# Splitting of the expert weights into high and low halves, spread over the steps of the graph pipeline with separate semaphores for each matrix

A Trainium2 kernel in raw Bass, reviewed for correctness before it was run.

## The reference

~~~python
import numpy as np
import jax
import jax.numpy as jnp
def _softmax(x, axis=-1):
    return jax.nn.softmax(x, axis=axis)
def _gelu(x):
    return jax.nn.gelu(x, approximate=True)
def _silu(x):
    return jax.nn.silu(x)
def _sigmoid(x):
    return jax.nn.sigmoid(x)
def _layernorm(x, axis=-1, eps=1e-05):
    m = jnp.mean(x, axis=axis, keepdims=True)
    v = jnp.var(x, axis=axis, keepdims=True)
    return (x - m) / jnp.sqrt(v + eps)
def _scatter_add(tgt, idx, src, axis=0):
    return tgt.at[idx].add(src)
def _segment_sum(src, seg, n):
    return jax.ops.segment_sum(src, seg, n)
kernel_name = 'mk_adj_ffn_d1_adj_r2_242290'
def setup_inputs(seed: int=0):
    np.random.seed(seed)
    _w = jnp.asarray
    def _rec_inputs():
        import jax
        import jax.numpy as jnp
        _gk = jax.random.key(seed)
        x = 7.22e-05 + 1 * jax.random.normal(jax.random.fold_in(_gk, 1), (128, 128, 128), jnp.float32)
        _a = jax.random.bernoulli(jax.random.fold_in(_gk, 2), 0.03125, (128, 128, 128))
        _a = jnp.logical_or(_a, jnp.swapaxes(_a, -1, -2))
        _a = jnp.logical_or(_a, jnp.eye(128, dtype=bool))
        _af = _a.astype(jnp.float32)
        _af = _af * jax.random.uniform(jax.random.fold_in(_gk, 3), (128, 128, 128), jnp.float32, 0.05, 1)
        adj = _af
        return (x, adj)
    x, adj = _rec_inputs()
    def _L0_gnn_setup():
        import jax, jax.numpy as jnp
        import numpy as np
        B, K, H = (32, 512, 128)
        LN_EPS = 1e-05
        def layer_norm(x, gamma, beta):
            mu = jnp.mean(x, axis=-1, keepdims=True)
            var = jnp.mean(jnp.square(x - mu), axis=-1, keepdims=True)
            return (x - mu) * jax.lax.rsqrt(var + LN_EPS) * gamma + beta
        key = jax.random.key(seed)
        k1, k2, k3, k4 = jax.random.split(key, 4)
        x = jax.random.normal(k1, (B, K, H), dtype=jnp.float32)
        adj = jax.random.uniform(k2, (B, K, K), dtype=jnp.float32)
        s = 1.0 / np.sqrt(H)
        W_rel = jax.random.normal(k3, (H, H), dtype=jnp.float32) * s
        b_rel = jnp.zeros((H,), dtype=jnp.float32)
        W_root = jax.random.normal(k4, (H, H), dtype=jnp.float32) * s
        ln_gamma = jnp.ones((H,), dtype=jnp.float32)
        ln_beta = jnp.zeros((H,), dtype=jnp.float32)
        return {'x': x, 'adj': adj, 'W_rel': W_rel, 'b_rel': b_rel, 'W_root': W_root, 'ln_gamma': ln_gamma, 'ln_beta': ln_beta}
    _L0_gnn_all = _L0_gnn_setup()
    _L0_gnn_in = {k: v for k, v in _L0_gnn_all.items() if k in ('W_rel', 'b_rel', 'W_root', 'ln_gamma', 'ln_beta')}
    del _L0_gnn_all
    def _L0_ffn_setup():
        import jax, jax.numpy as jnp
        import numpy as np
        B, S, D, H, E, K = (8, 4096, 128, 512, 8, 2)
        key = jax.random.key(seed)
        ks = jax.random.split(key, 7)
        s_in = 1.0 / np.sqrt(D)
        s_hid = 1.0 / np.sqrt(H)
        return {'x': jax.random.normal(ks[0], (B, S, D), dtype=jnp.float32), 'Wg': jax.random.uniform(ks[1], (E, D), jnp.float32, -s_in, s_in), 'bg': jax.random.uniform(ks[2], (E,), jnp.float32, -s_in, s_in), 'W1': jax.random.uniform(ks[3], (E, H, D), jnp.float32, -s_in, s_in), 'b1': jax.random.uniform(ks[4], (E, H), jnp.float32, -s_in, s_in), 'W2': jax.random.uniform(ks[5], (E, D, H), jnp.float32, -s_hid, s_hid), 'b2': jax.random.uniform(ks[6], (E, D), jnp.float32, -s_hid, s_hid)}
    _L0_ffn_all = _L0_ffn_setup()
    _L0_ffn_in = {k: v for k, v in _L0_ffn_all.items() if k in ('Wg', 'bg', 'W1', 'b1', 'W2', 'b2')}
    del _L0_ffn_all
    return {'x': x, 'adj': adj, 'L0_gnn_W_rel': _L0_gnn_in['W_rel'], 'L0_gnn_b_rel': _L0_gnn_in['b_rel'], 'L0_gnn_W_root': _L0_gnn_in['W_root'], 'L0_gnn_ln_gamma': _L0_gnn_in['ln_gamma'], 'L0_gnn_ln_beta': _L0_gnn_in['ln_beta'], 'L0_ffn_Wg': _L0_ffn_in['Wg'], 'L0_ffn_bg': _L0_ffn_in['bg'], 'L0_ffn_W1': _L0_ffn_in['W1'], 'L0_ffn_b1': _L0_ffn_in['b1'], 'L0_ffn_W2': _L0_ffn_in['W2'], 'L0_ffn_b2': _L0_ffn_in['b2']}
def reference(x, adj, L0_gnn_W_rel, L0_gnn_b_rel, L0_gnn_W_root, L0_gnn_ln_gamma, L0_gnn_ln_beta, L0_ffn_Wg, L0_ffn_bg, L0_ffn_W1, L0_ffn_b1, L0_ffn_W2, L0_ffn_b2):
    import jax
    import jax.numpy as jnp
    def _L0_gnn_ref(x, adj, W_rel, b_rel, W_root, ln_gamma, ln_beta):
        import jax, jax.numpy as jnp
        import numpy as np
        B, K, H = (32, 512, 128)
        LN_EPS = 1e-05
        def layer_norm(x, gamma, beta):
            mu = jnp.mean(x, axis=-1, keepdims=True)
            var = jnp.mean(jnp.square(x - mu), axis=-1, keepdims=True)
            return (x - mu) * jax.lax.rsqrt(var + LN_EPS) * gamma + beta
        h = layer_norm(x, ln_gamma, ln_beta)
        agg = jnp.einsum('bij,bjh->bih', adj, h)
        conv = jnp.einsum('bkh,ho->bko', agg, W_rel) + b_rel + jnp.einsum('bkh,ho->bko', h, W_root)
        return x + jax.nn.relu(conv)
    def _L0_ffn_ref(x, Wg, bg, W1, b1, W2, b2):
        import jax, jax.numpy as jnp
        import numpy as np
        B, S, D, H, E, K = (8, 4096, 128, 512, 8, 2)
        gate_scores = jnp.einsum('bsd,ed->bse', x, Wg) + bg
        topk_scores, topk_idx = jax.lax.top_k(gate_scores, K)
        topk_probs = jax.nn.softmax(topk_scores, axis=-1)
        combine = jnp.sum(topk_probs[..., None] * jax.nn.one_hot(topk_idx, E, dtype=x.dtype), axis=-2)
        out = jnp.zeros_like(x)
        for e in range(E):
            h = jax.nn.relu(jnp.einsum('bsd,hd->bsh', x, W1[e]) + b1[e])
            y = jnp.einsum('bsh,dh->bsd', h, W2[e]) + b2[e]
            out = out + combine[..., e:e + 1] * y
        return out
    x = x + _L0_gnn_ref(_layernorm(x, axis=-1), adj, L0_gnn_W_rel, L0_gnn_b_rel, L0_gnn_W_root, L0_gnn_ln_gamma, L0_gnn_ln_beta)
    x = x + _L0_ffn_ref(_layernorm(x, axis=-1), L0_ffn_Wg, L0_ffn_bg, L0_ffn_W1, L0_ffn_b1, L0_ffn_W2, L0_ffn_b2)
    return x
_drawn_inputs = setup_inputs
def setup_inputs(seed=0):
    import zlib
    import numpy as np
    out = dict(_drawn_inputs(seed))
    spreads = {'L0_gnn_b_rel': (0.0, 0.268), 'L0_gnn_ln_gamma': (1.0, 0.2), 'L0_gnn_ln_beta': (0.0, 0.1)}
    factors = {'L0_ffn_bg': 3.484, 'L0_ffn_b1': 8.0, 'L0_ffn_b2': 7.536}
    for name, (base, spread) in spreads.items():
        noise = np.random.default_rng([zlib.crc32(name.encode()), seed]).standard_normal(out[name].shape)
        drawn = base * np.exp(spread * noise) if base else spread * noise
        out[name] = jnp.asarray(drawn.astype(out[name].dtype))
    for name, factor in factors.items():
        out[name] = (out[name] * factor).astype(out[name].dtype)
    return out
~~~

## The kernel before

This version passed the check below.

Parts that the change does not touch are left out, as marked.

~~~python
from contextlib import ExitStack
import concourse.bass as bass
from concourse import mybir
F32 = mybir.dt.float32
F32R = mybir.dt.float32r
BF16 = mybir.dt.bfloat16
I32 = mybir.dt.int32
U32 = mybir.dt.uint32
ALU = mybir.AluOpType
ACT = mybir.ActivationFunctionType
X = mybir.AxisListType.X
EPS = 1e-5
SPARE = 512
def build_gnn_moe(nc, x, adj, w_rel, b_rel, w_root, gamma, beta, w_gate, b_gate, w1, b1, w2, b2, out):
    P = 128
    GRAPHS = x.shape[0]
    T = GRAPHS * P
    GB = 4
    GROUPS = GRAPHS // GB
    E = w_gate.shape[1]
    TOP = 2
    H = w1.shape[2]
    HC = H // P
    SLOT = 512
    SB = SLOT // P
    SLOTS = TOP * T // SLOT + E - 1
    CAP = T + SLOT
    ROWS = E * CAP + SLOT
    META_ID, META_GAP, META_FIRST = P, P + 1, P + 2
    ROW = P + 3
    W1C, W2C = 2 * H + HC, 2 * H + 1
    TILES = T // SLOT
    routed = nc.dram_tensor("routed_rows", [ROWS, ROW], F32).ap()
    w1_split = nc.dram_tensor("w1_split", [E, P, W1C], F32).ap()
    w2_split = nc.dram_tensor("w2_split", [E, P, W2C], F32).ap()
# ... lines 36 to 38 left out
    with ExitStack() as ctx:
        def sb(name, shape, dt=F32):
            return ctx.enter_context(nc.sbuf_tensor(name, shape, dt))
        def sem(name):
            return ctx.enter_context(nc.semaphore(name))
        bank = [ctx.enter_context(nc.psum_tensor(f"bank{i}", [P, 512], F32)) for i in range(8)]
# ... lines 45 to 106 left out
        place_i = sb("place_i", [P, 4, GB, TOP], I32)
        w_raw = sb("w_raw", [P, 2, E, H])
        b1_raw = sb("b1_raw", [P, E, HC])
        b2_raw = sb("b2_raw", [P, E, 1])
        w1_sp = sb("w1_sp", [P, W1C])
        w2_sp = sb("w2_sp", [P, W2C])
        length = sb("length", [P, E])
        over = sb("over", [P, E, TILES])
        tiles = sb("tiles", [P, E])
        upto = sb("upto", [P, E])
        tri_t = sb("tri_t", [P, E, E])
        past = sb("past", [P, SLOTS, E])
        pasted = sb("pasted", [P, SLOTS, E])
        s_exp = sb("s_exp", [P, SLOTS])
        s_start = sb("s_start", [P, SLOTS])
        s_row = sb("s_row", [P, SLOTS])
        s_live = sb("s_live", [P, SLOTS])
        s_new = sb("s_new", [P, SLOTS])
        ends_f = sb("ends_f", [P, E])
        ends = sb("ends", [P, E], I32)
        table = sb("table", [P, SLOTS + 2, 8], I32)
        xin = sb("xin", [P, 4, SB, ROW])
        w1_s = [sb(f"w1_s{i}", [P, W1C], F32R) for i in range(2)]
        w2_s = [sb(f"w2_s{i}", [P, W2C], F32R) for i in range(2)]
        x_hi = [sb(f"x_hi{i}", [P, SLOT], F32R) for i in range(2)]
        x_lo = [sb(f"x_lo{i}", [P, SLOT], F32R) for i in range(2)]
        h_s = sb("h_s", [P, HC, SLOT])
        h_hi = [[sb(f"h_hi{i}{c}", [P, SLOT], F32R) for c in range(HC)] for i in range(2)]
        h_lo = [[sb(f"h_lo{i}{c}", [P, SLOT], F32R) for c in range(HC)] for i in range(2)]
        yT_s = sb("yT_s", [P, 2, SLOT])
        y_s = sb("y_s", [P, 2, SB, P])
        row_id = sb("row_id", [P, 4, SB], I32)
        gaps = sb("gaps", [P, 4, SB, 2])
        powers = sb("powers", [P, 4, SB, 2])
        denom = sb("denom", [P, SB])
        inverse = sb("inverse", [P, SB])
        weight = sb("weight", [P, 4, SB])
        params_loaded = sem("params_loaded")
        b_rel_loaded = sem("b_rel_loaded")
        waits_passed = sem("waits_passed")
        pool_step = sem("pool_step")
        consts_ready = sem("consts_ready")
        split_ready = sem("split_ready")
        bias_ready = sem("bias_ready")
        rows_picked = sem("rows_picked")
        dve_step = sem("dve_step")
        raw_loaded = sem("raw_loaded")
        w_high = sem("w_high")
        w_split = sem("w_split")
        w_stored = sem("w_stored")
        x_loaded = [sem(f"x_loaded{i}") for i in range(2)]
        adj_loaded = [sem(f"adj_loaded{i}") for i in range(2)]
        xstat_done = sem("xstat_done")
        xmv_done = sem("xmv_done")
        xvar_done = sem("xvar_done")
        xroot_done = sem("xroot_done")
        xinv_done = sem("xinv_done")
        xscale_done = sem("xscale_done")
        n_ready = sem("n_ready")
        xl_ready = sem("xl_ready")
        nT_done = sem("nT_done")
        adjT_done = sem("adjT_done")
        hT_ready = sem("hT_ready")
        adjT_ready = sem("adjT_ready")
        rel_done = sem("rel_done")
        rel_ready = sem("rel_ready")
        conv_done = sem("conv_done")
        x1_ready = sem("x1_ready")
        x1_stored = [sem(f"x1_stored{i}") for i in range(2)]
        ystat_done = sem("ystat_done")
        ymv_done = sem("ymv_done")
        yvar_done = sem("yvar_done")
        yroot_done = sem("yroot_done")
        yinv_done = sem("yinv_done")
        yscale_done = sem("yscale_done")
        y_ready = sem("y_ready")
        yT_done = sem("yT_done")
        yT_ready = sem("yT_ready")
        gate_done = sem("gate_done")
        score_ready = sem("score_ready")
        top_ready = sem("top_ready")
        gap_ready = sem("gap_ready")
        which_ready = sem("which_ready")
        hot_ready = sem("hot_ready")
        mask_ready = sem("mask_ready")
        added_ready = sem("added_ready")
        seen_ready = sem("seen_ready")
        rank_done = sem("rank_done")
        place_ready = sem("place_ready")
        placed_ready = sem("placed_ready")
# ... lines 197 to 223 left out
        N_PARAMS = 6
        def at_least(eng, s, value):
            if isinstance(value, int) and value <= 0:
                return
            eng.wait_ge(s, value)
        def apart(eng):
            eng.sem_inc(waits_passed, 1)
        def num(t, c):
            return 4 * t + c
        def uses(t, c, ring):
            return t * (4 // ring) + c // ring + 1
        def pipeline(eng, step, first_full, n, lag_end):
            rounds = (n - first_full) // 4
# ... lines 237 to 243 left out
        def runs(t, c, lag, n):
            i = 4 * t + c if isinstance(t, int) else None
            return i is None or 0 <= i - lag < n
        A_FULL, A_LAG = 5, 3
        B_FULL, B_LAG = 4, 2
        B_LAST = SLOTS - 1
        def run_a(eng, step):
            pipeline(eng, step, A_FULL, GROUPS - 1, 1 + A_LAG)
        def run_b(eng, step):
            pipeline(eng, step, B_FULL, B_LAST, 1 + B_LAG)
        block = ctx.enter_context(nc.Block())
        @block.sync
        def _(sp):
            def load(t, c):
                g, p = num(t, c), c % 2
                at_least(sp, xl_ready, g - 1)
                at_least(sp, n_ready, g - 1)
                sp.dma_start(x_in[:, p, :, :], x_g[g]).then_inc(x_loaded[p], 16)
                at_least(sp, adjT_done, g - 1)
                sp.dma_start(adj_in[:, p, :, :], adj_g[g]).then_inc(adj_loaded[p], 16)
            def store(t, c):
                g, p = num(t, c), c % 2
                sp.wait_ge(x1_ready, g + 1)
                sp.dma_start(out_g[g], x1_s[:, p, :, :]).then_inc(x1_stored[p], 16)
            def load_params(*pairs):
                for dst, src in pairs:
                    sp.dma_start(dst, src).then_inc(params_loaded, 16)
            sp.dma_start(x_in[:, 0, :, :], x_g[0]).then_inc(x_loaded[0], 16)
            sp.dma_start(b_rel_s[:, :], b_rel.partition_broadcast(P)).then_inc(b_rel_loaded, 16)
            load_params((gamma_s[:, :], gamma), (beta_s[:, :], beta), (w_rel_s[:, :], w_rel), (w_root_s[:, :], w_root))
            sp.dma_start(adj_in[:, 0, :, :], adj_g[0]).then_inc(adj_loaded[0], 16)
            load_params((b_gate_s[:, :], b_gate.partition_broadcast(P)))
            sp.wait_ge(consts_ready, 1)
            sp.dma_start(w_gate_s[:, 0:E], w_gate).then_inc(params_loaded, 16)
            half = E // 2
            raw_parts = [(w_raw[:, n, h:h + half, :], w[h:h + half].rearrange("e p c -> p e c"))
                         for n, w in enumerate((w1, w2)) for h in (0, half)]
            raw_parts += [(b1_raw[:, :, :], b1), (b2_raw[:, :, 0], b2)]
            def load_weights(parts):
                for dst, src in parts:
                    sp.dma_start(dst, src).then_inc(raw_loaded, 16)
            def store_weights(e):
                sp.wait_ge(w_split, e + 1)
                for both, split in ((w1_sp, w1_split), (w2_sp, w2_split)):
                    dst = split[e] if isinstance(e, int) else split[bass.ds(e, 1)].rearrange("a p c -> p (a c)")
                    sp.dma_start(dst, both[:, :]).then_inc(w_stored, 16)
            def step(t, c):
                if runs(t, c, -1, GROUPS):
                    load(t, c + 1)
                if runs(t, c, 1, GROUPS):
                    store(t, c - 1)
                if isinstance(t, int) and c < 3:
                    load_weights(raw_parts[2 * c:2 * c + 2])
                if not isinstance(t, int) and c == 6:
                    store_weights(t)
            pipeline(sp, step, 3, GROUPS - 1, 2)
            store_weights(E - 1)
            sp.wait_ge(ends_ready, 1)
            BOUNDED = "part P's arithmetic keeps each value in the bounds that the shapes give"
            _, list_ends = nc.values_load_multi_w_load_instructions(
                ends[0:1, :], engines=[mybir.EngineType.SP], min_val=0, max_val=ROWS - SLOT, skip_runtime_bounds_check_because=BOUNDED)
            for end in list_ends:
                dst = routed[bass.ds(end, SLOT), :].rearrange("(j p) d -> p j d", p=P)
                sp.dma_start(dst, fill[:, :, :]).then_inc(fill_stored, 16)
            sp.dma_start(routed[E * CAP:ROWS, :].rearrange("(j p) d -> p j d", p=P),
                         fill[:, :, :]).then_inc(fill_stored, 16)
            sp.dma_start(out[T:T + SPARE, :].rearrange("(j p) d -> p j d", p=P),
                         fill[:, :, 0:P]).then_inc(fill_stored, 16)
            sp.wait_ge(fill_stored, 16 * (E + 2))
            for r in range(4):
                sp.wait_ge(scattered[r], 128 * (GROUPS // 4))
            sp.wait_ge(w_stored, 32 * E)
            for p in range(2):
                sp.wait_ge(x1_stored[p], 16 * (GROUPS // 2))
            sp.wait_ge(table_ready, 1)
            def step_b(t, c):
                s = num(t, c)
                at = slice(s + 2, s + 3) if isinstance(s, int) else bass.ds(s + 2, 1)
                _, (row, e1, new1, e2, new2) = nc.values_load_multi_w_load_instructions(
                    table[0:1, at, 0:5].rearrange("p a c -> p (a c)"), engines=[mybir.EngineType.SP], min_val=0, max_val=ROWS - SLOT,
                    skip_runtime_bounds_check_because=BOUNDED)
                e1, e2 = (nc.s_assert_within(e, 0, E - 1, skip_runtime_bounds_check_because=BOUNDED) for e in (e1, e2))
                new1, new2 = (nc.s_assert_within(n, 0, 1, skip_runtime_bounds_check_because=BOUNDED) for n in (new1, new2))
                if runs(t, c, -2, SLOTS):
                    r = (c + 2) % 4
                    at_least(sp, xT_done, s - 1)
                    at_least(sp, gaps_ready, s - 1)
                    src = routed[bass.ds(row, SLOT), :].rearrange("(j p) d -> p j d", p=P)
                    sp.dma_start(xin[:, r, :, :], src).then_inc(xin_loaded[r], 16)
                if runs(t, c, -1, SLOTS):
                    p = (c + 1) % 2
                    at_least(sp, h_ready, HC * s)
                    sp.dma_start(w1_s[p][:, :].bitcast(F32), w1_split[bass.ds(e1, 1), :, :].rearrange("a p c -> p (a c)"),
                                 cond=new1).then_inc(w1_loaded[p], 16)
                if runs(t, c, 0, SLOTS):
                    p = c % 2
                    at_least(sp, yslotT_ready, s - 1)
                    sp.dma_start(w2_s[p][:, :].bitcast(F32), w2_split[bass.ds(e2, 1), :, :].rearrange("a p c -> p (a c)"),
                                 cond=new2).then_inc(w2_loaded[p], 16)
            step_b(0, -2)
            step_b(0, -1)
            pipeline(sp, step_b, 3, SLOTS - 2, 2)
            sp.wait_ge(added[0], 64 * ((SLOTS + 1) // 2))
            sp.wait_ge(added[1], 64 * (SLOTS // 2))
        @block.gpsimd
        def _(pool):
            nc.gpsimd.memset(w_gate_s[:, :], 0.0).then_inc(consts_ready, 1)
            nc.gpsimd.memset(ident[:, :], 0.0).then_inc(pool_step, 1)
            nc.gpsimd.memset(ones_bf[:, :], 1.0).then_inc(pool_step, 1)
            nc.gpsimd.memset(fill[:, :, :], 0.0).then_inc(pool_step, 1)
            pool.wait_ge(pool_step, 3)
            nc.gpsimd.affine_select(out=ident[:, :], in_=ident[:, :], compare_op=ALU.not_equal, fill=1.0,
# ... lines 356 to 363 left out
            made = 8
            for dst, n, pattern in ((expert_f[:, :], E, [[1, E]]), (base_f[:, :], E, [[CAP, E]]),
                                    (tile_f[:, :], TILES, [[SLOT, TILES]]), (slot_f[:, :], SLOTS, [[1, SLOTS]]),
                                    (order_f[:, :, :].rearrange("p e f -> p (e f)"), E * E, [[1, E], [-1, E]])):
                nc.gpsimd.iota(count_i[:, 0:n], pattern=pattern, base=0, channel_multiplier=0).then_inc(pool_step, 1)
                made += 1
                pool.wait_ge(pool_step, made)
                nc.gpsimd.tensor_copy(dst, count_i[:, 0:n]).then_inc(pool_step, 1)
                made += 1
                pool.wait_ge(pool_step, made)
# ... lines 374 to 377 left out
            def step(t, c):
                if runs(t, c, 3, GROUPS):
                    g, r = num(t, c - 3), (c - 3) % 4
                    pool.wait_ge(meta_ready, g + 1)
                    apart(pool)
                    for b in range(GB):
                        for k in range(TOP):
                            pool.indirect_dma_start(
                                out=routed, out_offset=bass.IndirectOffsetOnAxis(ap=place_i[:, r, b, k:k + 1], axis=0),
                                in_=rows_s[:, r, b, :], in_offset=None).then_inc(scattered[r], 16)
            run_a(pool, step)
            def step_b(t, c):
                if runs(t, c, 2, SLOTS):
                    s, p, r = num(t, c - 2), (c - 2) % 2, (c - 2) % 4
                    pool.wait_ge(y_weighted, s + 1)
                    pool.wait_ge(gaps_ready, s + 1)
                    at_least(pool, added[1 - p], 64 * uses(t, c - 3, 2) if c >= 3 or not isinstance(t, int) else 0)
                    apart(pool)
                    for j in range(SB):
                        pool.indirect_dma_start(
                            out=out, out_offset=bass.IndirectOffsetOnAxis(
                                ap=row_id[:, r, j:j + 1], axis=0),
                            in_=y_s[:, p, j, :], in_offset=None, compute_op=ALU.add,
# ... lines 401 to 403 left out
        def _(act):
# ... lines 405 to 407 left out
            def step(t, c):
                if runs(t, c, 0, GROUPS):
                    g, p = num(t, c), c % 2
                    act.wait_ge(nT_done, g + 1)
                    at_least(act, rel_done, g - 1)
                    at_least(act, conv_done, g - 1)
                    nc.scalar.activation(hT[:, p, :, :], ps_nT[:, :].rearrange("p (b t) -> p b t", b=GB),
                                         ACT.Identity, bias=beta_s[:, 0:1], scale=gamma_s[:, 0:1]).then_inc(hT_ready, 1)
                if runs(t, c, 2, GROUPS):
                    g, p = num(t, c - 2), (c - 2) % 2
                    act.wait_ge(yT_done, g + 1)
                    at_least(act, gate_done, g - 1)
                    nc.scalar.activation(yT[:, p, :, :], ps_yT[:, :].rearrange("p (b t) -> p b t", b=GB),
                                         ACT.Copy).then_inc(yT_ready, 1)
                if runs(t, c, 0, GROUPS):
                    g, p = num(t, c), c % 2
                    act.wait_ge(adjT_done, g + 1)
# ... lines 425 to 427 left out
                    nc.scalar.activation(rel_s[:, p, :, :], ps_rel[:, :].rearrange("p (b t) -> p b t", b=GB),
                                         ACT.Copy).then_inc(rel_ready, 1)
                if runs(t, c, 1, GROUPS):
                    act.wait_ge(yvar_done, num(t, c - 1) + 1)
                    nc.scalar.activation(yroot[:, :], yvar[:, :], ACT.Sqrt).then_inc(yroot_done, 1)
                if runs(t, c, 0, GROUPS):
                    g, p = num(t, c), c % 2
                    act.wait_ge(xscale_done, g + 1)
                    act.wait_ge(x_loaded[p], 16 * uses(t, c, 2))
                    at_least(act, x1_ready, g - 1)
                    for b in range(GB):
                        last = nc.scalar.activation(xl_s[:, p, b, :], x_in[:, p, b, :], ACT.Identity,
                                                    bias=xscale[:, 1, b:b + 1], scale=xscale[:, 0, b:b + 1])
                    last.then_inc(xl_ready, 1)
                if runs(t, c, -1, GROUPS):
                    x_root(t, c + 1)
                if runs(t, c, 1, GROUPS):
                    g, p, r = num(t, c - 1), (c - 1) % 2, (c - 1) % 4
                    act.wait_ge(yscale_done, g + 1)
                    if not isinstance(g, int) or g >= 4:
                        at_least(act, scattered[r], 128 * (uses(t, c - 1, 4) - 1))
                    for b in range(GB):
                        last = nc.scalar.activation(rows_s[:, r, b, 0:P], x1_s[:, p, b, :], ACT.Identity,
                                                    bias=yshift[:, b:b + 1], scale=yr[:, b:b + 1])
                    last.then_inc(y_ready, 1)
            x_root(0, 0)
            act.wait_ge(params_loaded, 16 * N_PARAMS)
            run_a(act, step)
            def step_b(t, c):
                s = num(t, c)
                if runs(t, c, 0, SLOTS):
                    p = c % 2
                    for hc in range(HC):
                        act.wait_ge(h_done, HC * s + hc + 1)
                        at_least(act, hlo_ready, HC * (s - 1) + hc + 1)
                        nc.scalar.activation(h_s[:, hc, :], ps_h[hc][:, :], ACT.Relu,
                                             bias=w1_s[p][:, 2 * H + hc:2 * H + hc + 1].bitcast(F32)).then_inc(h_ready, 1)
                    x_powers(t, c)
                if runs(t, c, -1, SLOTS):
                    x_high(t, c + 1)
                if runs(t, c, 2, SLOTS):
                    s2, p, r = num(t, c - 2), (c - 2) % 2, (c - 2) % 4
                    act.wait_ge(back_done, s2 + 1)
                    act.wait_ge(weight_ready, s2 + 1)
                    if not isinstance(s2, int) or s2 >= 2:
                        at_least(act, added[p], 64 * (uses(t, c - 2, 2) - 1))
                    for j in range(SB):
# ... lines 475 to 490 left out
        def _(dve):
# ... lines 492 to 515 left out
            def stage1(t, c):
# ... lines 517 to 525 left out
                for b in range(GB):
                    last = nc.vector.tensor_scalar(n_s[:, p, b, :], x_in[:, p, b, :], xmv[:, b, 0:1], xr[:, 1, b:b + 1],
                                                   ALU.subtract, ALU.mult)
                last.then_inc(n_ready, 1)
            def stage2_x1(t, c):
                g, p = num(t, c), c % 2
                dve.wait_ge(conv_done, g + 1)
                dve.wait_ge(xl_ready, g + 1)
                if not isinstance(g, int) or g >= 2:
                    at_least(dve, x1_stored[p], 16 * (uses(t, c, 2) - 1))
                at_least(dve, y_ready, g - 1)
# ... lines 537 to 574 left out
            def stage3_which(t, c):
# ... lines 576 to 580 left out
                last.then_inc(which_ready, 1)
                nc.vector.tensor_tensor(gap[:, p, :], top8[:, :, 1], top8[:, :, 0], ALU.subtract).then_inc(gap_ready, 1)
            def stage3_float(t, c):
                g, p = num(t, c), c % 2
# ... lines 585 to 613 left out
                nc.vector.tensor_tensor(placed[:, :, :, :], hot[:, p, :, :, :],
                                        place[:, :, :].unsqueeze(2).to_broadcast([P, GB, TOP, E]), ALU.mult).then_inc(placed_ready, 1)
            def stage4_meta(t, c):
                g, p, r = num(t, c), c % 2, c % 4
                dve.wait_ge(gap_ready, g + 1)
                dve.wait_ge(y_ready, g + 1)
                nc.vector.tensor_copy(rows_s[:, r, :, META_GAP], gap[:, p, :])
                nc.vector.tensor_copy(rows_s[:, r, :, META_FIRST], which_f[:, p, :, 0])
                ids_g = ids[:, GB * g:GB * g + GB] if isinstance(g, int) else ids[:, bass.ds(GB * g, GB)]
                nc.vector.tensor_copy(rows_s[:, r, :, META_ID].bitcast(I32), ids_g)
                dve.wait_ge(placed_ready, g + 1)
                nc.vector.tensor_reduce(place_f[:, :, :], placed[:, :, :, :], X, ALU.add).then_inc(placef_ready, 1)
            def stage4_int(t, c):
                g, r = num(t, c), c % 4
                dve.wait_ge(placef_ready, g + 1)
                nc.vector.tensor_copy(place_i[:, r, :, :], place_f[:, :, :]).then_inc(meta_ready, 1)
            stage1_stats(0, 0)
            stage1_aggr(0, 0)
            stage1_var(0, 0)
            dve.wait_ge(b_rel_loaded, 16)
            link(nc.vector.tensor_copy(b_part[:, 0, :], b_rel_s[:, :]))
            link(nc.vector.tensor_tensor(b_rest[:, 0, :], b_rel_s[:, :], b_part[:, 0, :], ALU.subtract))
            link(nc.vector.tensor_copy(b_part[:, 1, :], b_rest[:, 0, :]))
            link(nc.vector.tensor_tensor(b_rest[:, 1, :], b_rest[:, 0, :], b_part[:, 1, :], ALU.subtract))
            nc.vector.tensor_copy(b_part[:, 2, :], b_rest[:, 1, :]).then_inc(split_ready, 1)
            nc.vector.memset(seen[:, 0, :], 0.0).then_inc(seen_ready, 1)
            dve.wait_ge(rows_picked, 3)
            link(nc.vector.tensor_tensor(b_sum[:, :], b_row[:, 0, :], b_row[:, 1, :], ALU.add))
            link(nc.vector.tensor_tensor(b_sum[:, :], b_sum[:, :], b_row[:, 2, :], ALU.add))
            nc.vector.tensor_copy(b_rel3[:, :, :], b_sum[:, :].unsqueeze(1).to_broadcast([P, GB, P])).then_inc(bias_ready, 1)
            dve.wait_ge(params_loaded, 16 * N_PARAMS)
            ORDER = ((stage1, 0), (stage4_place, 3), (stage2_x1, 1), (stage4_pick, 3), (stage2_stats, 1), (stage4_meta, 3),
                     (stage2_aggr, 1), (stage4_int, 3), (stage1_stats, -1), (stage2_var, 1), (stage1_aggr, -1),
                     (stage3_score, 2), (stage1_var, -1), (stage3_top, 2), (stage3_which, 2), (stage2_root, 1),
                     (stage3_float, 2), (stage2_shift, 1), (stage3_hot, 2), (stage3_mask, 2), (stage3_add, 2),
                     (stage3_seen, 2))
            def step(t, c):
                for part, lag in ORDER:
                    if runs(t, c, lag, GROUPS):
                        part(t, c - lag)
                if isinstance(t, int) and c == A_FULL - 1:
                    split_weights(0)
                if isinstance(t, int) and c == GROUPS - 1:
                    split_weights(E - 1)
                if not isinstance(t, int) and c == A_FULL + 3:
                    split_weights(t + 1)
            def split_weights(e):
                dve.wait_ge(raw_loaded, 16 * 6)
                at_least(dve, w_stored, 32 * e)
                halves = []
                for both, bias in ((w1_sp, b1_raw), (w2_sp, b2_raw)):
                    raw = bias[:, e, :] if isinstance(e, int) else bias[:, bass.ds(e, 1), :].rearrange("p a c -> p (a c)")
                    nc.vector.tensor_copy(both[:, 2 * H:], raw)
                for n, both in enumerate((w1_sp, w2_sp)):
                    one = e if isinstance(e, int) else bass.ds(e, 1)
                    raw = w_raw[:, n, one, :] if isinstance(e, int) else w_raw[:, n, one, :].rearrange("p a c -> p (a c)")
                    halves.append((both, raw))
                    nc.vector.tensor_copy(both[:, 0:H].bitcast(F32R), raw).then_inc(w_high, 1)
                dve.wait_ge(w_high, 2 * (e + 1))
                for both, raw in halves:
                    last = nc.vector.tensor_tensor(both[:, H:2 * H].bitcast(F32R), raw, both[:, 0:H], ALU.subtract)
                last.then_inc(w_split, 1)
            run_a(dve, step)
            dve.wait_ge(lengths_done, 1)
            link(nc.vector.tensor_copy(length[:, :], ps_rank[:, 0:E]))
            link(nc.vector.tensor_tensor(ends_f[:, :], length[:, :], base_f[:, :], ALU.add))
            nc.vector.tensor_copy(ends[:, :], ends_f[:, :]).then_inc(ends_ready, 1)
            link(nc.vector.tensor_tensor(over[:, :, :], length[:, :].unsqueeze(2).to_broadcast([P, E, TILES]),
                                         tile_f[:, :].unsqueeze(1).to_broadcast([P, E, TILES]), ALU.is_gt))
            link(nc.vector.tensor_reduce(tiles[:, :], over[:, :, :], X, ALU.add))
            link(nc.vector.tensor_scalar(tri_t[:, :, :], order_f[:, :, :], 0.0, None, ALU.is_ge))
            link(nc.vector.tensor_tensor(tri_t[:, :, :], tri_t[:, :, :], tiles[:, :].unsqueeze(1).to_broadcast([P, E, E]), ALU.mult))
            link(nc.vector.tensor_reduce(upto[:, :], tri_t[:, :, :], X, ALU.add))
            link(nc.vector.tensor_tensor(past[:, :, :], slot_f[:, :].unsqueeze(2).to_broadcast([P, SLOTS, E]),
                                         upto[:, :].unsqueeze(1).to_broadcast([P, SLOTS, E]), ALU.is_ge))
            link(nc.vector.tensor_reduce(s_exp[:, :], past[:, :, :], X, ALU.add))
            link(nc.vector.tensor_tensor(pasted[:, :, :], past[:, :, :], tiles[:, :].unsqueeze(1).to_broadcast([P, SLOTS, E]), ALU.mult))
            link(nc.vector.tensor_reduce(s_start[:, :], pasted[:, :, :], X, ALU.add))
            link(nc.vector.tensor_scalar(s_live[:, :], s_exp[:, :], float(E), float(SLOT), ALU.is_lt, ALU.mult))
            link(nc.vector.tensor_tensor(s_row[:, :], slot_f[:, :], s_start[:, :], ALU.subtract))
            link(nc.vector.tensor_tensor(s_row[:, :], s_row[:, :], s_live[:, :], ALU.mult))
            link(nc.vector.scalar_tensor_tensor(out=s_row[:, :], in0=s_exp[:, :], scalar=float(CAP), in1=s_row[:, :],
                                                op0=ALU.mult, op1=ALU.add))
            link(nc.vector.tensor_scalar(s_exp[:, :], s_exp[:, :], float(E - 1), None, ALU.min))
            nc.vector.memset(s_new[:, 0:2], 1.0)
            link(nc.vector.tensor_tensor(s_new[:, 2:SLOTS], s_exp[:, 2:SLOTS], s_exp[:, 0:SLOTS - 2], ALU.not_equal))
            link(nc.vector.memset(table[:, :, :], 0))
            nc.vector.tensor_copy(table[:, 0:SLOTS, 0], s_row[:, :])
            nc.vector.tensor_copy(table[:, 1:SLOTS + 1, 1], s_exp[:, :])
            nc.vector.tensor_copy(table[:, 1:SLOTS + 1, 2], s_new[:, :])
            nc.vector.tensor_copy(table[:, 2:SLOTS + 2, 3], s_exp[:, :])
            nc.vector.tensor_copy(table[:, 2:SLOTS + 2, 4], s_new[:, :]).then_inc(table_ready, 1)
            def x_low(t, c):
                s, p = num(t, c), c % 2
                dve.wait_ge(xhi_ready, s + 1)
                at_least(dve, h_done, HC * (s - 1))
                nc.vector.tensor_tensor(x_lo[p][:, :], ps_xT[:, :], x_hi[p][:, :].bitcast(F32), ALU.subtract).then_inc(xlo_ready, 1)
                r = c % 4
                dve.wait_ge(xin_loaded[r], 16 * uses(t, c, 4))
                if not isinstance(s, int) or s >= 4:
                    at_least(dve, added[p], 64 * (uses(t, c, 2) - 2))
                nc.vector.tensor_copy(row_id[:, r, :], xin[:, r, :, META_ID].bitcast(I32))
                nc.vector.tensor_copy(gaps[:, r, :, 0], xin[:, r, :, META_GAP])
                own = s_exp[:, s:s + 1] if isinstance(s, int) else s_exp[:, bass.ds(s, 1)]
                nc.vector.scalar_tensor_tensor(out=gaps[:, r, :, 1], in0=xin[:, r, :, META_FIRST], scalar=own, in1=xin[:, r, :, META_GAP],
                                               op0=ALU.not_equal, op1=ALU.mult).then_inc(gaps_ready, 1)
            def step_b(t, c):
# ... lines 721 to 726 left out
                if runs(t, c, 0, SLOTS):
                    s, p = num(t, c), c % 2
                    for hc in range(HC):
# ... lines 730 to 732 left out
                        nc.vector.tensor_tensor(h_lo[p][hc][:, :], h_s[:, hc, :], h_hi[p][hc][:, :].bitcast(F32),
                                                ALU.subtract).then_inc(hlo_ready, 1)
                        if hc == HC - 2 and runs(t, c, -1, SLOTS):
                            x_low(t, c + 1)
                if runs(t, c, 0, SLOTS):
# ... lines 738 to 748 left out
        def _(pe):
# ... lines 750 to 752 left out
            def blk(bank_, b):
                return bank_[:, b * P:(b + 1) * P]
            def step(t, c):
                if runs(t, c, 3, GROUPS):
                    g, p, r = num(t, c - 3), (c - 3) % 2, (c - 3) % 4
                    pe.wait_ge(mask_ready, g + 1)
# ... lines 759 to 765 left out
                    nc.tensor.matmul(rank, ones_bf[:, :], seen[:, r, :].unsqueeze(1).to_broadcast([P, GB, E]),
                                     start=False, stop=True).then_inc(rank_done, 1)
                if runs(t, c, 0, GROUPS):
                    g, p = num(t, c), c % 2
                    pe.wait_ge(n_ready, g + 1)
# ... lines 771 to 778 left out
                    last.then_inc(adjT_done, 1)
                if runs(t, c, 2, GROUPS):
                    g, r = num(t, c - 2), (c - 2) % 4
                    pe.wait_ge(y_ready, g + 1)
# ... lines 783 to 785 left out
                    last.then_inc(yT_done, 1)
                if runs(t, c, 0, GROUPS):
                    g, p = num(t, c), c % 2
                    pe.wait_ge(hT_ready, g + 1)
# ... lines 790 to 792 left out
                    last.then_inc(rel_done, 1)
                if runs(t, c, 2, GROUPS):
                    g, p = num(t, c - 2), (c - 2) % 2
                    pe.wait_ge(yT_ready, g + 1)
# ... lines 797 to 799 left out
                    last.then_inc(gate_done, 1)
                if runs(t, c, 0, GROUPS):
                    g, p = num(t, c), c % 2
                    at_least(pe, x1_ready, g - 1)
                    nc.tensor.matmul(ps_conv[p][:, :], ones_bf[:, :], b_rel3[:, :, :].rearrange("p b t -> p (b t)"), start=True, stop=False)
                    for b in range(GB):
                        nc.tensor.matmul(blk(ps_conv[p], b), hT[:, p, b, :], w_root_s[:, :], start=False, stop=False)
                if runs(t, c, 0, GROUPS):
                    g, p = num(t, c), c % 2
                    pe.wait_ge(rel_ready, g + 1)
# ... lines 810 to 813 left out
            run_a(pe, step)
            pe.wait_ge(seen_ready, GROUPS + 1)
            pe.wait_ge(place_ready, GROUPS)
            nc.tensor.matmul(ps_rank[:, 0:E], ones_bf[:, :], seen[:, GROUPS % 4, :], start=True, stop=True).then_inc(lengths_done, 1)
            def x_turn(t, c):
                s, r = num(t, c), c % 4
# ... lines 820 to 824 left out
            def step_b(t, c):
                if runs(t, c, 0, SLOTS):
# ... lines 827 to 829 left out
                    for hc in range(HC):
                        at_least(pe, h_ready, HC * (s - 1) + hc + 1)
                        high = w1_s[p][:, hc * P:(hc + 1) * P]
                        low = w1_s[p][:, H + hc * P:H + (hc + 1) * P]
                        nc.tensor.matmul(ps_h[hc][:, :], high, x_hi[p][:, :], start=True, stop=False)
                        nc.tensor.matmul(ps_h[hc][:, :], high, x_lo[p][:, :], start=False, stop=False)
                        nc.tensor.matmul(ps_h[hc][:, :], low, x_hi[p][:, :], start=False, stop=True).then_inc(h_done, 1)
                if runs(t, c, 2, SLOTS):
                    s, p = num(t, c - 2), (c - 2) % 2
# ... lines 839 to 845 left out
                if runs(t, c, 1, SLOTS):
# ... lines 847 to 849 left out
                    for hc in range(HC):
                        pe.wait_ge(hlo_ready, HC * s + hc + 1)
                        high = w2_s[p][:, hc * P:(hc + 1) * P]
                        low = w2_s[p][:, H + hc * P:H + (hc + 1) * P]
                        nc.tensor.matmul(ps_y[:, :], high, h_hi[p][hc][:, :], start=hc == 0, stop=False)
                        nc.tensor.matmul(ps_y[:, :], high, h_lo[p][hc][:, :], start=False, stop=False)
                        last = nc.tensor.matmul(ps_y[:, :], low, h_hi[p][hc][:, :], start=False, stop=hc == HC - 1)
                    last.then_inc(yslot_done, 1)
            x_turn(0, 0)
            run_b(pe, step_b)
def kernel(x, adj, L0_gnn_W_rel, L0_gnn_b_rel, L0_gnn_W_root, L0_gnn_ln_gamma, L0_gnn_ln_beta,
# ... lines 861 to 884 left out
    for name, a in laid.items():
        a = np.ascontiguousarray(a)
        arrays[f"in_{name}"] = a
        args.append(nc.dram_tensor(f"in_{name}", a.shape, mybir.dt.from_np(a.dtype), kind="ExternalInput").ap())
    tokens = graphs * nodes
    out = nc.dram_tensor("out_rows", [tokens + SPARE, d], F32, kind="ExternalOutput").ap()
    build_gnn_moe(nc, *args, out)
    r = run_bass_kernel_spmd(nc, [arrays], core_ids=[0])
    return np.reshape(r.results[0]["out_rows"][:tokens], (graphs, nodes, d))
~~~

## The change

For each expert, the vector engine splits W1 and W2 into a rounded high half and a remainder, and SP stores both to DRAM for the later expert phase. Until now all of an expert's split work fell at the end of one pipeline step. The change cuts it into four parts (W1 high, W1 low, W2 high, W2 low) and gives one part to each of the four steps of a loop trip, so that no step of the trip carries the whole load. `w_split` and `w_stored` become one semaphore per matrix, so W1 and W2 can be split and stored independently.

~~~diff
--- before.py
+++ after.py
@@ -151,10 +151,10 @@
         rows_picked = sem("rows_picked")
         dve_step = sem("dve_step")
         raw_loaded = sem("raw_loaded")
         w_high = sem("w_high")
-        w_split = sem("w_split")
-        w_stored = sem("w_stored")
+        w_split = [sem(f"w{i + 1}_is_split") for i in range(2)]
+        w_stored = [sem(f"w{i + 1}_stored") for i in range(2)]
         x_loaded = [sem(f"x_loaded{i}") for i in range(2)]
         adj_loaded = [sem(f"adj_loaded{i}") for i in range(2)]
         xstat_done = sem("xstat_done")
         xmv_done = sem("xmv_done")
@@ -282,12 +282,12 @@
             def load_weights(parts):
                 for dst, src in parts:
                     sp.dma_start(dst, src).then_inc(raw_loaded, 16)
             def store_weights(e):
-                sp.wait_ge(w_split, e + 1)
-                for both, split in ((w1_sp, w1_split), (w2_sp, w2_split)):
+                for n, (both, split) in enumerate(((w1_sp, w1_split), (w2_sp, w2_split))):
+                    sp.wait_ge(w_split[n], e + 1)
                     dst = split[e] if isinstance(e, int) else split[bass.ds(e, 1)].rearrange("a p c -> p (a c)")
-                    sp.dma_start(dst, both[:, :]).then_inc(w_stored, 16)
+                    sp.dma_start(dst, both[:, :]).then_inc(w_stored[n], 16)
             def step(t, c):
                 if runs(t, c, -1, GROUPS):
                     load(t, c + 1)
                 if runs(t, c, 1, GROUPS):
@@ -311,9 +311,10 @@
                          fill[:, :, 0:P]).then_inc(fill_stored, 16)
             sp.wait_ge(fill_stored, 16 * (E + 2))
             for r in range(4):
                 sp.wait_ge(scattered[r], 128 * (GROUPS // 4))
-            sp.wait_ge(w_stored, 32 * E)
+            for n in range(2):
+                sp.wait_ge(w_stored[n], 16 * E)
             for p in range(2):
                 sp.wait_ge(x1_stored[p], 16 * (GROUPS // 2))
             sp.wait_ge(table_ready, 1)
             def step_b(t, c):
@@ -650,30 +651,29 @@
             def step(t, c):
                 for part, lag in ORDER:
                     if runs(t, c, lag, GROUPS):
                         part(t, c - lag)
-                if isinstance(t, int) and c == A_FULL - 1:
-                    split_weights(0)
-                if isinstance(t, int) and c == GROUPS - 1:
-                    split_weights(E - 1)
-                if not isinstance(t, int) and c == A_FULL + 3:
-                    split_weights(t + 1)
-            def split_weights(e):
-                dve.wait_ge(raw_loaded, 16 * 6)
-                at_least(dve, w_stored, 32 * e)
-                halves = []
-                for both, bias in ((w1_sp, b1_raw), (w2_sp, b2_raw)):
-                    raw = bias[:, e, :] if isinstance(e, int) else bias[:, bass.ds(e, 1), :].rearrange("p a c -> p (a c)")
-                    nc.vector.tensor_copy(both[:, 2 * H:], raw)
-                for n, both in enumerate((w1_sp, w2_sp)):
-                    one = e if isinstance(e, int) else bass.ds(e, 1)
-                    raw = w_raw[:, n, one, :] if isinstance(e, int) else w_raw[:, n, one, :].rearrange("p a c -> p (a c)")
-                    halves.append((both, raw))
+                if not isinstance(t, int):
+                    split_weights(t + 1, c - A_FULL)
+                elif c == A_FULL - 1:
+                    for part in range(4):
+                        split_weights(0, part)
+                elif c >= GROUPS - 1:
+                    split_weights(E - 1, c - (GROUPS - 1))
+            def split_weights(e, part):
+                def of(whole):
+                    return whole[:, e, :] if isinstance(e, int) else whole[:, bass.ds(e, 1), :].rearrange("p a c -> p (a c)")
+                n, low = divmod(part, 2)
+                both = (w1_sp, w2_sp)[n]
+                raw = of(w_raw[:, n, :, :])
+                if low:
+                    dve.wait_ge(w_high, 2 * e + n + 1)
+                    nc.vector.tensor_tensor(both[:, H:2 * H].bitcast(F32R), raw, both[:, 0:H], ALU.subtract).then_inc(w_split[n], 1)
+                else:
+                    dve.wait_ge(raw_loaded, 16 * 6)
+                    at_least(dve, w_stored[n], 16 * e)
+                    nc.vector.tensor_copy(both[:, 2 * H:], of((b1_raw, b2_raw)[n]))
                     nc.vector.tensor_copy(both[:, 0:H].bitcast(F32R), raw).then_inc(w_high, 1)
-                dve.wait_ge(w_high, 2 * (e + 1))
-                for both, raw in halves:
-                    last = nc.vector.tensor_tensor(both[:, H:2 * H].bitcast(F32R), raw, both[:, 0:H], ALU.subtract)
-                last.then_inc(w_split, 1)
             run_a(dve, step)
             dve.wait_ge(lengths_done, 1)
             link(nc.vector.tensor_copy(length[:, :], ps_rank[:, 0:E]))
             link(nc.vector.tensor_tensor(ends_f[:, :], length[:, :], base_f[:, :], ALU.add))
~~~

## The check

The check is the build for the chip, then a run in the instruction-level simulator with its race detector on. The run must end, and the outputs must be finite and agree with the reference within bounds. The ways it can end:

A. it passes
B. a data race: two accesses to the same memory (SBUF, PSUM or DRAM) that nothing orders, a PSUM bank conflict among them
C. a semaphore race: a wait that different increments can meet, or an increment or clear that is not ordered with a wait and can change what the wait sees
D. deadlock or hang: instructions wait on each other for ever, whether the build finds the cycle, the simulator stops, or the run times out
E. NaN or inf turns up in an output or on the way
F. wrong values: finite, but they differ from the reference by more than the check allows
G. a read of memory that was never written or still holds another tile's data, or an access out of bounds
H. the build refuses the kernel: no space, an operand or instruction that the hardware rules do not allow, or a check of the builder such as low-precision accumulation
I. the chip stops the program with an error

## The review, before the run

The body of `pipeline` is not shown. Its shape follows from the calls: a prologue with `t = 0` and c below `first_full`, a loop whose c covers four values from `first_full`, then an epilogue with absolute c up to `n + lag_end - 1`. GROUPS = 32 and E = 8. On DVE the loop has (31-5)//4 = 6 trips with c = 5..8, and the epilogue has c = 29..34. On SP it has 7 trips with c = 3..6.

**Coverage of the parts.** Expert 0 is split at c = 4 with all four parts. Experts 1..6 come from `split_weights(t + 1, c - A_FULL)` with parts 0..3. Expert 7 comes from c = 31..34, again parts 0..3. No part is missed, and `divmod` never gives n = 2.

**Counts.** `w_high` gets two increments per expert, in the order W1 then W2, so the wait on `2 * e + n + 1` names the right copy. Each `w_split[n]` gets one increment per expert, against `e + 1`. Each `w_stored[n]` gets 16 per expert and ends at 128, which matches `16 * E`. These are safe.

**Data.** `w1_sp` is rewritten only after `at_least(dve, w_stored[n], 16 * e)`. SP reads it only after `w_split[n]`. The bias copy precedes the signalling instruction on DVE, as before. The slices through `of` keep the old shapes, and the F32R bitcasts and arithmetic are unchanged. The two extra semaphores are few against the 256 on the core, of which some are reserved.

**Cross-engine order of the new waits.** This is the place that deserves the least trust. The wait for the previous store used to stand at the end of DVE step 4t+8. For W1 it now stands at the end of step 4t+5, three steps earlier, and SP's program has not moved.

In DVE trip t at c = 5, part 0 of expert t+1 waits for `w_stored[0]` >= 16(t+1). That needs the W1 stores of experts 0..t.

SP issues expert t's store under `if not isinstance(t, int) and c == 6`. In that same step, and before it, SP runs `store(t, c - 1)`. That is group 4t+5, behind `sp.wait_ge(x1_ready, g + 1)`, so SP needs `x1_ready` >= 4t+6.

`(stage2_x1, 1)` in `ORDER` has lag 1, so DVE produces x1 of group 4t+5 in step 4t+6. At the end of step 4t+5 the last x1 made is that of group 4t+4, and `x1_ready` stands at 4t+5.

With t = 0:
- DVE finishes the stages of step 5, so `x1_ready` = 5.
- DVE then enters `split_weights(1, 0)` and waits for `w_stored[0]` >= 16. The value is 0.
- SP, in trip 0 at c = 6, can get past `load(0, 7)`: it needs `xl_ready`, `n_ready` and `adjT_done` >= 6, all concerning group 5, which its consumers handle in step 5.
- SP stops at `store(0, 5)`, waiting for `x1_ready` >= 6.
- `store_weights(0)` is the next thing in SP's stream. `w_split[0]` has been 1 since the prologue, but SP cannot reach it.

Each engine runs its own stream in order, as the Trainium skill's "Trainium Architecture — The Big Picture" describes, so neither wait can be passed over. No other engine increments `w_stored`, and stage2_x1 is DVE work. The cycle is closed: DVE waits for SP's W1 store, and SP waits for DVE's next x1.

The old position was safe because DVE had passed step 4t+6 before waiting. Parts 2 and 3, at c = 7 and 8, would still be safe. The epilogue is safe too: at c = 31 DVE needs expert 6's store, which SP issues after x1 of group 29, made in DVE step 30. Only part 0 in the loop closes the cycle, on its first trip. SP's `store_weights` could move earlier in the trip, or part 0 to a step after c = 5.

A race ahead of this point is unlikely, since every reuse of `w1_sp` and `w2_sp` is guarded.

Chances: A 3%, B 1%, C 1%, D 93%, E 0%, F 1%, G 0%, H 1%, I 0%.

Forecast: D.

## The result

The version deadlocked.

~~~text
DeadlockException: Deadlock detected!
simulate(): machine quiescent with 5 timeline(s) still parked — deadlock:
  core 0 I-1528: parked on SemWait { wait: SyncWait { sync_type: semaphore, id: 127, ant_name: Some("nT_done"), wait_mode: sem_ge_reg, wait_value: None, wait_reg: Some("Activation_tmp_1512") }, receive_overhead_ns: 4 }
  core 0 I-154: parked on SemWait { wait: SyncWait { sync_type: semaphore, id: 134, ant_name: Some("x1_ready"), wait_mode: sem_ge_reg, wait_value: None, wait_reg: Some("SP_tmp_131") }, receive_overhead_ns: 0 }
  core 0 I-4095: parked on SemWait { wait: SyncWait { sync_type: semaphore, id: 125, ant_name: Some("n_ready"), wait_mode: sem_ge_reg, wait_value: None, wait_reg: Some("PE_tmp_4092") }, receive_overhead_ns: 12 }
  core 0 I-5152: parked on SemWait { wait: SyncWait { sync_type: semaphore, id: 113, ant_name: Some("w1_stored"), wait_mode: sem_ge_reg, wait_value: None, wait_reg: Some("DVE_tmp_2569") }, receive_overhead_ns: 11 }
  core 0 I-907: parked on SemWait { wait: SyncWait { sync_type: semaphore, id: 159, ant_name: Some("meta_ready"), wait_mode: sem_ge_reg, wait_value: None, wait_reg: Some("Pool_tmp_904") }, receive_overhead_ns: 8 }
  Core 0: DVE waits for SP, SP waits for DVE.
  The program has branches, so an instruction said to be still to come may never run.
  Core 0: DVE is stuck at I-5152 (FusedRegOps, just before kernel.py:674): w1_stored (Sem113) is 0 and must be >= 16. SP I-162 (DMACopy, kernel.py:289) would add 16, but comes 3 instructions after I-154, where SP is stuck; 1 more instruction would add to it.
  Core 0: SP is stuck at I-154 (DMACopy, kernel.py:267): x1_ready (Sem134) is 5 and must be >= 6. DVE I-2472 (TensorScalarPtr, kernel.py:538) adds 1 on each pass of its loop, and DVE is stuck in that loop at I-5152; 7 more instructions would add to it.
  Core 0: ACT is stuck at I-1528 (EventSemaphore, just before kernel.py:415): nT_done (Sem127) is 6 and must be >= 7. PE I-4039 (Matmult, kernel.py:773) adds 1 on each pass of its loop, and PE is stuck in that loop at I-4095; 6 more instructions would add to it.
  Core 0: PE is stuck at I-4095 (EventSemaphore, just before kernel.py:773): n_ready (Sem125) is 6 and must be >= 7. DVE I-2457 (TensorScalarPtr, kernel.py:528) adds 1 on each pass of its loop, and DVE is stuck in that loop at I-5152; 6 more instructions would add to it.
[cut]
~~~

## The repair

A later version passed the same check. Against the failing version:

~~~diff
--- before.py
+++ after.py
@@ -276,34 +276,35 @@
             sp.wait_ge(consts_ready, 1)
             sp.dma_start(w_gate_s[:, 0:E], w_gate).then_inc(params_loaded, 16)
             half = E // 2
             raw_parts = [(w_raw[:, n, h:h + half, :], w[h:h + half].rearrange("e p c -> p e c"))
                          for n, w in enumerate((w1, w2)) for h in (0, half)]
             raw_parts += [(b1_raw[:, :, :], b1), (b2_raw[:, :, 0], b2)]
             def load_weights(parts):
                 for dst, src in parts:
                     sp.dma_start(dst, src).then_inc(raw_loaded, 16)
-            def store_weights(e):
-                for n, (both, split) in enumerate(((w1_sp, w1_split), (w2_sp, w2_split))):
-                    sp.wait_ge(w_split[n], e + 1)
-                    dst = split[e] if isinstance(e, int) else split[bass.ds(e, 1)].rearrange("a p c -> p (a c)")
-                    sp.dma_start(dst, both[:, :]).then_inc(w_stored[n], 16)
+            def store_weights(e, n):
+                both, split = ((w1_sp, w1_split), (w2_sp, w2_split))[n]
+                sp.wait_ge(w_split[n], e + 1)
+                dst = split[e] if isinstance(e, int) else split[bass.ds(e, 1)].rearrange("a p c -> p (a c)")
+                sp.dma_start(dst, both[:, :]).then_inc(w_stored[n], 16)
             def step(t, c):
                 if runs(t, c, -1, GROUPS):
                     load(t, c + 1)
                 if runs(t, c, 1, GROUPS):
                     store(t, c - 1)
                 if isinstance(t, int) and c < 3:
                     load_weights(raw_parts[2 * c:2 * c + 2])
-                if not isinstance(t, int) and c == 6:
-                    store_weights(t)
+                if not isinstance(t, int) and c in (4, 6):
+                    store_weights(t, (c - 4) // 2)
             pipeline(sp, step, 3, GROUPS - 1, 2)
-            store_weights(E - 1)
+            for n in range(2):
+                store_weights(E - 1, n)
             sp.wait_ge(ends_ready, 1)
             BOUNDED = "part P's arithmetic keeps each value in the bounds that the shapes give"
             _, list_ends = nc.values_load_multi_w_load_instructions(
                 ends[0:1, :], engines=[mybir.EngineType.SP], min_val=0, max_val=ROWS - SLOT, skip_runtime_bounds_check_because=BOUNDED)
             for end in list_ends:
                 dst = routed[bass.ds(end, SLOT), :].rearrange("(j p) d -> p j d", p=P)
                 sp.dma_start(dst, fill[:, :, :]).then_inc(fill_stored, 16)
             sp.dma_start(routed[E * CAP:ROWS, :].rearrange("(j p) d -> p j d", p=P),
                          fill[:, :, :]).then_inc(fill_stored, 16)
~~~

## Why

The fault is a wait that moved on one engine while the step that satisfies it stayed where it was on another.

In the version before, DVE split expert t+1 at `c == A_FULL + 3`, the end of step 4t+8. The change gives one part to each loop step with `split_weights(t + 1, c - A_FULL)`. Part 0, the high half of W1, now falls at the end of step 4t+5. It waits with `at_least(dve, w_stored[n], 16 * e)`, which for e = t+1 needs the W1 stores of experts 0 to t. SP still issues expert t's store at `c == 6` of its own trip, that is in step 4t+6.

Code order on the two engines:
- SP, step 4t+6: first `load(t, c + 1)`, then `store(t, c - 1)` with `sp.wait_ge(x1_ready, g + 1)` for g = 4t+5, and only then `store_weights(t)`.
- DVE: part 0 ends step 4t+5. `stage2_x1`, which has lag 1 in `ORDER`, makes x1 of group 4t+5 in step 4t+6, after part 0.

So the store that DVE waits for stands behind SP's wait, and the x1 that SP waits for stands behind DVE's wait.

The numbers of the message place this in the first trip, t = 0:
- "w1_stored (Sem113) is 0 and must be >= 16" is `16 * e` with e = 1, so DVE is in part 0 of expert 1, at c = 5.
- "x1_ready (Sem134) is 5 and must be >= 6" is g + 1 with g = 5, so SP is at c = 6. Steps 0 to 5 of DVE made x1 of groups 0 to 4, hence the 5.
- SP I-162 would add the 16, "but comes 3 instructions after I-154, where SP is stuck".
- The tool sums it up: "DVE waits for SP, SP waits for DVE."

PE and ACT are followers. PE wants `n_ready` >= 7 for group 6, which DVE makes in step 6, and ACT wants `nT_done` >= 7, which PE makes. Pool is parked on `meta_ready`, a DVE signal. Its value is not printed and its line of explanation is cut away, so that it merely follows is a reading of the code.

The repair's decisive line is `if not isinstance(t, int) and c in (4, 6):` with `store_weights(t, (c - 4) // 2)`. W1 is now stored at c = 4. There the newest store that SP has had to get past is that of group 4t+3, so it needs `x1_ready` >= 4t+4, which DVE reaches in step 4t+4, before part 0 in step 4t+5. `w_split[0]` >= t+1 is met too: at the end of step 4 for expert 0, and by step 4t+2 for later experts. W2 stays at c = 6. Its part 2 waits at the end of DVE step 4t+7, after x1 of group 4t+5 was made in step 4t+6, so it closes no cycle.

Giving `store_weights` the argument `n` is what lets W1 move without W2. The loop `for n in range(2):` after the pipeline only keeps both stores of the last expert. Nothing was loosened: every wait on `w_split` and `w_stored` remains, so the repair cures the order and does not hide it. The waits `w_high`, the count `16 * E` and the arithmetic of the split had no part in the fault.

The body of `pipeline` is left out. The trip ranges are inferred from its calls, and the semaphore values agree with them. Moving part 0 to a DVE step after c = 5 should also break the cycle (not run).

## On a chip

The harm would be real: the cycle lies in the program's own semaphore waits, so on a chip DVE and SP would stop in the first loop trip and the run would end in a timeout (not run). This rests on the code and on the Trainium skill's "Debugging Trainium Hangs", which names an unsatisfiable set of semaphore waits as a cause of kernel hangs.

## The review in hindsight

The review was right in both cause and letter. The deciding step was to notice that the wait for W1's store "now stands at the end of step 4t+5, three steps earlier, and SP's program has not moved", and then to read what SP does before `store_weights` in the same step.

Working it out for t = 0 gave the values that the tool later printed: `x1_ready` at 5 with 6 needed, and `w_stored[0]` at 0 with 16 needed. The review also cleared the matching counts first, so the balance of increments and waits did not pass for proof of order.

Its claim that parts 2 and 3 "would still be safe" is borne out by the repair, which leaves W2's store at c = 6 and passes. Its first suggested cure, moving SP's store earlier in the trip, is the one the repair uses, for W1 only. No real flaw stands out.

## What to carry to other kernels

When work is spread over pipeline steps, a wait that moves earlier must be checked against everything the signalling engine has to get past before it signals. Write the step of each wait and each increment as a formula in the trip number, for both engines, and look for a wait that precedes the work which the other engine needs first. Counts that balance over the whole run do not show this; here every count matched and the first loop trip still deadlocked.
